# A change to a kernel

A Trainium2 kernel in raw Bass. Each change is traced through the code before it is run; then its result is given, and at the end why.

## The kernel

This version passes the check below. Parts that the changes do not touch are left out, as marked.

~~~python
import concourse.bass as bass
from concourse import mybir
from contextlib import ExitStack
def gated_block(nc, x, token_ids, ctx_w, g_xattn, g_ffn, gate_w, gate_b, val_w, val_b, out_w, out_b, out):
    f32, f16, bf16 = mybir.dt.float32, mybir.dt.float16, mybir.dt.bfloat16
    i32, u32 = mybir.dt.int32, mybir.dt.uint32
    ALU, ACT, AX = mybir.AluOpType, mybir.ActivationFunctionType, mybir.AxisListType
    P = 128
    B, S, D = x.shape
    N = B * S
    E = ctx_w.shape[0]
    KD = D // P
    H = gate_w.shape[1] // KD
    TILES = N // P
    UNITS = TILES + E - 1
    COLS = N // P
    PER_EXPERT = 25000 // E
    HC = H // D
    G = H // P
    EPS = 1e-5
    MAGIC = 12582912.0
    H_SCALE, W_SCALE, GU_SCALE = 64.0, 256.0, 4.0
    QMAX = 127.0
    CEIL = MAGIC * P
    OFF = 2 * N
    XG, XT = 5, 4
    MEAN, RSTD, TOKEN, ROW = D, D + 1, D + 2, D + 3
    XR = 8
    EARLY = 3
    BEFORE_EARLY = UNITS - 3
    W_SLOT = 6
    GAMMA_SLOT = (4, 8, 12)
    PAIRS = 3 * G // 2
    x_rows = x.rearrange("b s d -> (b s) d")
    out_rows = out.rearrange("b s d -> (b s) d")
    tok_v = token_ids.rearrange("b (q c) -> (b q) c", c=COLS)
    x1_rows = nc.dram_tensor("x1_rows", (N, ROW), f32, kind="Internal").ap()
    ctx = ExitStack()
    with ctx:
        def sb(name, shape, dt):
            return ctx.enter_context(nc.sbuf_tensor(name, shape, dt))
        def sem(name):
            return ctx.enter_context(nc.semaphore(name))
# ... lines 44 to 72 left out
        tanh_g = sb("tanh_g", [P, 2], f32)
        y_scale = sb("y_scale", [P, 1], f32)
        abs_sum = sb("abs_sum", [P, PAIRS], f32)
        gam = sb("gam", [P, 3], f32)
        inv_gam = sb("inv_gam", [P, 3], f32)
        out_gam = sb("out_gam", [P, 1], f32)
# ... lines 79 to 103 left out
        row_hot = turned[:, :, :].rearrange("p a b -> p (a b)").rearrange("p (c r) -> p c r", r=P)
        unit_hot = gu_sb[:, 0:COLS * UNITS].bitcast(f16).rearrange("p (k c u) -> p k c u", k=2, c=COLS)
        def areas_of(region):
            at = 0
            def area(n, dt=f32):
                nonlocal at
                v = region[:, at:at + n]
                at += n
                assert at <= region.shape[1]
                return v if dt == f32 else v.bitcast(dt)
            return area
        area = areas_of(raw_flat[:, 0:2 * G * D])
        bias_g, bias_v, bias_o = area(H), area(H), area(D)
        g_sb = area(2 * 2 * D).rearrange("p (b d) -> p b d", b=2)
        v_sb = area(2 * 2 * D).rearrange("p (b d) -> p b d", b=2)
        x1_in = area(XR * ROW).rearrange("p (b d) -> p b d", b=XR)
        xn = area(D)
        xq = area(D)
        xi = area(D // 2, bf16)
        xiT = area(D, bf16).rearrange("p (b k m) -> p b k m", b=2, m=P)
        y_out = area(2 * D).rearrange("p (b d) -> p b d", b=2)
        sc = area(16 * TILES).rearrange("p (t k) -> p t k", k=16)
        row_at = area(XT)
        area = areas_of(w_both[:, :])
        z = area(2 * H).rearrange("p (b d) -> p b d", b=2)
        zq = area(H)
        zi = area(H // 2, bf16)
        ziT = area(H // 2, bf16).rearrange("p (h m) -> p h m", m=P)
        banks = ctx.enter_context(nc.psum_tensor("banks", [P, 8, D], f32))
        bank = [banks[:, i, :] for i in range(8)]
        hT_ps, a_ps, guT_ps, y_ps = bank[0:4]
        small = bank[6]
        prefix_ps = small[:, 0:(COLS + 1) * E]
        perm_ps = small[:, 128:128 + UNITS]
        gam_ps = bank[7]
        g_ps = (banks[:, 4:6, :], banks[:, 0:2, :])
        v_ps = banks[:, 6:8, :]
        o_ps = bank[2]
        tok_loaded, gates_loaded = sem("tok_loaded"), sem("gates_loaded")
        ctx_loaded = [sem(f"ctx_loaded{e}") for e in range(E)]
        raw_loaded = [sem(f"raw_loaded{n}") for n in range(12)]
        consts_made, consts32, consts16 = sem("consts_made"), sem("consts32"), sem("consts16")
        mask_made, prefix_done, hot_made, perm_done = sem("mask_made"), sem("prefix_done"), sem("hot_made"), sem("perm_done")
        route_step, gather_ready, scatter_ready, experts_ready = (
            sem("route_step"), sem("gather_ready"), sem("scatter_ready"), sem("experts_ready"))
        row_loaded, named = [sem(f"row_loaded{n}") for n in range(XT)], sem("named")
        unit_hot_made, silu_first = sem("unit_hot_made"), sem("silu_first")
        whi_made, wlo_made = sem("whi_made"), sem("wlo_made")
        tanh_made, yscale_made = sem("tanh_made"), sem("yscale_made")
        gathered = [sem(f"gathered{n}") for n in range(XG)]
# ... lines 154 to 158 left out
        a_done, silu_made, gu_made = sem("a_done"), sem("silu_made"), sem("gu_made")
        guT_done, guThi_made, guTlo_made = sem("guT_done"), sem("guThi_made"), sem("guTlo_made")
        y_done, x1_made = sem("y_done"), sem("x1_made")
        abs_summed, gam_done, gam_step, gam_made = sem("abs_summed"), sem("gam_done"), sem("gam_step"), sem("gam_made")
        rounded, signed = sem("rounded"), sem("signed")
        bias_loaded = sem("bias_loaded")
        x1_loaded = [sem(f"x1_loaded{n}") for n in range(XT)]
        xn_made, x_step, xs_made, xq_made, xi_made, x_turned = (
            sem("xn_made"), sem("x_step"), sem("xs_made"), sem("xq_made"), sem("xi_made"), sem("x_turned"))
        g_done, v_done, g_made, v_made, s_made, z_made, z_last = (
            sem("g_done"), sem("v_done"), sem("g_made"), sem("v_made"), sem("s_made"), sem("z_made"), sem("z_last"))
# ... lines 170 to 172 left out
        xs2_made, zs2_made, outgam_made, bias_scaled = sem("xs2_made"), sem("zs2_made"), sem("outgam_made"), sem("bias_scaled")
        o_done, o_made, biased, stored = sem("o_done"), sem("o_made"), sem("biased"), [sem("stored0"), sem("stored1")]
        block = ctx.enter_context(nc.Block())
        def flat(ap):
            return ap.rearrange("p a b -> p (a b)")
        @block.sync
        def _(sp):
            sp.dma_start(tok[:, :], tok_v).then_inc(tok_loaded, 16)
            for e in range(E):
                sp.dma_start(flat(raw[:, 2 * G + KD * e:2 * G + KD * (e + 1), :]), ctx_w[e, :, :]).then_inc(ctx_loaded[e], 16)
            sp.dma_start(gates[:, 0:1], g_xattn.partition_broadcast(P)).then_inc(gates_loaded, 16)
            sp.dma_start(gates[:, 1:2], g_ffn.partition_broadcast(P)).then_inc(gates_loaded, 16)
            for q in range(XG):
                sp.wait_ge(gathered[q], 16)
            for n in range(12):
                if n >= XG:
                    sp.wait_ge(gathered[n % XG], 16 * (n // XG + 1))
                m, q = n // 4, n % 4
                if n == 8:
                    sp.wait_ge(whi_made, E * KD // 2)
                    sp.wait_ge(wlo_made, E * KD // 2)
                w = (gate_w, val_w, out_w)[m]
                sp.dma_start(flat(raw[:, m * G + 4 * q:m * G + 4 * q + 4, :]), w[:, q * H:(q + 1) * H]).then_inc(raw_loaded[n], 16)
            sp.wait_ge(signed, G)
            sp.dma_start(bias_g, gate_b.partition_broadcast(P)).then_inc(bias_loaded, 16)
            sp.dma_start(bias_v, val_b.partition_broadcast(P)).then_inc(bias_loaded, 16)
            sp.dma_start(bias_o, out_b.partition_broadcast(P)).then_inc(bias_loaded, 16)
            def stored_units(count):
                for n in range(2):
                    sp.wait_ge(scattered[n], 16 * ((count + 1 - n) // 2))
            def load_rows(t):
                if t >= XT:
                    sp.wait_ge(xn_made, t - XT + 1)
                if t >= XR:
                    sp.wait_ge(o_made, t - XR + 1)
                sp.dma_start(x1_in[:, t % XR, :], x1_rows[t * P:(t + 1) * P, :]).then_inc(x1_loaded[t % XT], 16)
            def load_tokens(t):
                if t >= XT:
                    sp.wait_ge(stored[t % 2], 16 * ((t - XT) // 2 + 1))
                sp.dma_start(row_at[:, t % XT:t % XT + 1], x1_rows[t * P:(t + 1) * P, TOKEN:ROW],
                             allow_slow_non_contiguous=True).then_inc(row_loaded[t % XT], 16)
            def turn_x(t):
                sp.wait_ge(xi_made, t + 1)
                if t >= 2:
                    sp.wait_ge(v_done, 2 * (t - 1))
                sp.dma_start_transpose(xiT[:, t % 2, :, :], xi).then_inc(x_turned, 16)
            def turn_z(t, half):
                sp.wait_ge(zi_made[half], t + 1)
                if t >= 1:
                    sp.wait_ge(z_read[half], t)
                sp.dma_start_transpose(ziT[:, half * G // 2:(half + 1) * G // 2, :],
                                       zi[:, half * H // 2:(half + 1) * H // 2]).then_inc(z_turned[half], 16)
            stored_units(BEFORE_EARLY)
            for t in range(EARLY):
                load_rows(t)
                load_tokens(t)
            turn_x(0)
            turn_x(1)
            stored_units(UNITS)
            for t in range(EARLY, XT):
                load_rows(t)
                load_tokens(t)
            for t in range(TILES + 1):
                if 3 <= t < TILES - 1:
                    load_tokens(t + 1)
                if t >= 1:
                    turn_z(t - 1, 0)
                    turn_z(t - 1, 1)
                if t + 2 < TILES:
# ... lines 242 to 244 left out
            for n in range(2):
                sp.wait_ge(stored[n], 16 * TILES // 2)
        @block.gpsimd
        def _(pool):
# ... lines 249 to 251 left out
            nc.gpsimd.memset(before16[:, :], 1.0).then_inc(consts_made, 1)
            pool.wait_ge(consts_made, 1)
            nc.gpsimd.affine_select(out=before16[:, :], in_=before16[:, :], compare_op=ALU.is_gt, fill=0.0,
                                    base=0, pattern=[[1, P]], channel_multiplier=-1).then_inc(consts16, 1)
            nc.gpsimd.memset(ident32[:, :], 0.0).then_inc(consts_made, 1)
            pool.wait_ge(consts_made, 2)
            nc.gpsimd.affine_select(out=ident32[:, :], in_=ident32[:, :], compare_op=ALU.not_equal, fill=1.0,
                                    base=0, pattern=[[-1, P]], channel_multiplier=1).then_inc(consts_made, 1)
            for ap, pattern, first, step in ((iota_unit, [[P, UNITS]], 0, 0), (iota_id, [[1, COLS]], 1, COLS),
                                             (iota_place, [[P, UNITS]], 0, 1), (iota_col, [[1, P]], 0, 0)):
                nc.gpsimd.iota(ap, pattern=pattern, base=first, channel_multiplier=step,
                               allow_small_or_imprecise_dtypes=True).then_inc(consts32, 1)
            for ap, value in ((halves[:, 0:1], -0.5), (halves[:, 1:2], EPS),
                              (magic[:, 0:1], MAGIC), (magic[:, 1:2], -MAGIC), (ones32[:, :], 1.0)):
                nc.gpsimd.memset(ap, value).then_inc(consts32, 1)
            pool.wait_ge(consts_made, 3)
            nc.gpsimd.tensor_copy(ident16[:, :], ident32[:, :]).then_inc(consts16, 1)
            def gather(j):
                if j >= XG:
                    pool.wait_ge(x1_made, j - XG + 1)
                nc.gpsimd.indirect_dma_start(
                    out=xg[:, j % XG, :], out_offset=None, in_=x_rows,
                    in_offset=bass.IndirectOffsetOnAxis(ap=gather_at[:, j:j + 1], axis=0)).then_inc(gathered[j % XG], 16)
            def scatter(j):
                if j == 0:
                    pool.wait_ge(scatter_ready, 1)
                if j == BEFORE_EARLY:
                    for t in range(EARLY):
                        pool.wait_ge(x1_loaded[t], 16)
                        pool.wait_ge(row_loaded[t], 16)
                pool.wait_ge(named, j + 1)
                pool.wait_ge(x1_ready, j + 1)
                nc.gpsimd.indirect_dma_start(
                    out=x1_rows, out_offset=bass.IndirectOffsetOnAxis(ap=scatter_at[:, j:j + 1], axis=0),
# ... lines 286 to 288 left out
            def rstd_of(var, to, kind, stats, n, made):
                pool.wait_ge(stats, n + 1)
                if n:
                    pool.wait_ge(made, n)
                eps = var_eps[:, kind:kind + 1]
                nc.gpsimd.tensor_tensor(eps, var, halves[:, 1:2], ALU.add).then_inc(eps_added, 1)
                eps_adds[0] += 1
                pool.wait_ge(eps_added, eps_adds[0])
                nc.gpsimd.tensor_tensor(to, eps, halves[:, 0:1], ALU.pow).then_inc(made, 1)
            def unit_rstd(j):
                rstd_of(mean_var[:, 1:2], rstd[:, :], 0, unit_aggr, j, rstd_made)
            def x1_rstd(j):
                column = x1_sb[:, j % 2, RSTD:RSTD + 1]
                rstd_of(column, column, 1, x1_stats, j, x1_ready)
                nc.gpsimd.tensor_copy(x1_sb[:, j % 2, TOKEN:ROW].bitcast(u32), gather_at[:, j:j + 1]).then_inc(named, 1)
            def round_pair(p):
                m = p // (G // 2)
                if p % (G // 2) == 0:
                    pool.wait_ge(gam_made, m + 1)
                    for q in range(4):
                        pool.wait_ge(raw_loaded[4 * m + q], 16)
                w = flat(raw[:, 2 * p:2 * p + 2, :])
                nc.gpsimd.tensor_scalar(w, w, inv_gam[:, m:m + 1], magic[:, 0:1], ALU.mult, ALU.add).then_inc(rounded, 1)
            pool.wait_ge(consts32, 10)
            pool.wait_ge(gather_ready, 1)
            for j in range(XG):
                gather(j)
# ... lines 316 to 328 left out
            def unshift_z(t):
                pool.wait_ge(zq_made[0], t + 1)
                if t >= 1:
                    pool.wait_ge(z_turned[0], 16 * t)
                nc.gpsimd.tensor_scalar(zi[:, 0:H // 2], zq[:, 0:H // 2], magic[:, 1:2], one[:, 0:1],
                                        ALU.add, ALU.mult).then_inc(zi_made[0], 1)
            def z_pair(t, c, width=2 * D):
                pool.wait_ge(s_made, 2 * t + c + 1)
                pool.wait_ge(v_made, 2 * t + c + 1)
                nc.gpsimd.tensor_tensor(z[:, t % 2, 2 * D * c:2 * D * c + width], g_sb[:, c, 0:width],
                                        v_sb[:, c, 0:width], ALU.mult).then_inc(z_made, 1)
            def add_bias(t):
                pool.wait_ge(xn_made, t + 1)
                v = x1_in[:, t % XR, 0:D]
                nc.gpsimd.tensor_tensor(v, v, bias_o, ALU.add).then_inc(biased, 1)
            def store(t):
                pool.wait_ge(o_made, t + 1)
                n = t % XT
                nc.gpsimd.indirect_dma_start(
                    out=out_rows, out_offset=bass.IndirectOffsetOnAxis(ap=row_at[:, n:n + 1].bitcast(u32), axis=0),
                    in_=y_out[:, t % 2, :], in_offset=None).then_inc(stored[t % 2], 16)
            pool.wait_ge(bias_scaled, 1)
            add_bias(0)
            add_bias(1)
            pool.wait_ge(y_done, UNITS)
            for t in range(TILES):
                if t >= 1:
                    z_pair(t - 1, 1)
                if t >= 3:
                    store(t - 3)
                if 1 <= t < TILES - 1:
                    add_bias(t + 1)
                if t >= 1:
                    unshift_z(t - 1)
                z_pair(t, 0)
            z_pair(TILES - 1, 1, D)
            for t in range(TILES - 3, TILES):
                store(t)
        @block.tensor
        def _(pe):
            pe.wait_ge(consts16, 3)
            pe.wait_ge(mask_made, 1)
            mask_flat = flat(mask[:, :, :])
            nc.tensor.matmul(prefix_ps, before16[:, :], mask_flat, start=True, stop=False)
            for s in range(1, COLS + 1):
                last = nc.tensor.matmul(prefix_ps[:, s * E:], ones16[:, :], mask_flat[:, 0:(COLS + 1 - s) * E],
                                        start=False, stop=(s == COLS))
            last.then_inc(prefix_done, 1)
            pe.wait_ge(unit_hot_made, 1)
            for c in range(COLS):
                pe.wait_ge(hot_made, c + 1)
                last = nc.tensor.matmul(perm_ps, row_hot[:, c, :], unit_hot[:, 1, c, :],
                                        start=(c == 0), stop=(c == COLS - 1))
            last.then_inc(perm_done, 1)
            def turn_h(j):
                pe.wait_ge(h_made, j + 1)
                for k in range(KD):
                    last = nc.tensor.transpose(hT_ps[:, k * P:(k + 1) * P], h_sb[:, k * P:(k + 1) * P], ident32[:, :])
                last.then_inc(hT_done, 1)
            def expert_of(j):
                return pe.value_load(expert_row[0:1, bass.ds(j, 1)], min_val=0, max_val=(E - 1) * KD)
            def product(acc, hi, lo, e4, experts=None, between=None):
                if experts is not None:
                    pe.wait_ge(whi_made, experts * KD // 2)
                for i, (a, w) in enumerate(((hi, w_hi), (lo, w_hi), (hi, w_lo))):
                    if i == 2 and experts is not None:
                        pe.wait_ge(wlo_made, experts * KD // 2)
                    if i == 1 and between is not None:
                        between()
                    for k in range(KD):
                        last = nc.tensor.matmul(acc[:, :], a[:, k * P:(k + 1) * P], flat(w[:, bass.ds(e4 + k, 1), :]),
                                                start=(k == 0 and i == 0), stop=(k == KD - 1 and i == 2))
                return last
            def turn_gu(j):
                pe.wait_ge(gu_made, j + 1)
                for k in range(KD):
                    last = nc.tensor.transpose(guT_ps[:, k * P:(k + 1) * P], gu_sb[:, k * P:(k + 1) * P], ident32[:, :])
                last.then_inc(guT_done, 1)
            def slot(j, before=True, unit=True, after=True):
                if before:
                    turn_gu(j - 1)
                if unit:
                    e4 = expert_of(j)
                    pe.wait_ge(hTlo_made, j + 1)
                    product(a_ps, hT_hi, hT_lo, e4, j + 1 if isinstance(j, int) and j < E else None).then_inc(a_done, 1)
                if after:
                    turn_h(j + 1)
                if before:
                    e4 = expert_of(j - 1)
                    pe.wait_ge(guTlo_made, j)
                    if not (isinstance(j, int) and j == 1):
                        pe.wait_ge(x1_made, j - 1)
                    product(y_ps, guT_hi, guT_lo, e4).then_inc(y_done, 1)
            def sum_gamma(m):
                pe.wait_ge(abs_summed, G // 2 * (m + 1))
                pe.wait_ge(consts32, 10)
                if m:
                    pe.wait_ge(gam_made, m)
                of = slice(G // 2 * m, G // 2 * (m + 1))
                nc.tensor.matmul(gam_ps[:, of], ones32[:, :], abs_sum[:, of], start=True, stop=True).then_inc(gam_done, 1)
            turn_h(0)
            pe.wait_ge(experts_ready, 1)
            slot(0, before=False)
            for j in range(1, GAMMA_SLOT[2] + 1):
                slot(j)
                if j in GAMMA_SLOT:
                    sum_gamma(GAMMA_SLOT.index(j))
            with pe.Fori(GAMMA_SLOT[2] + 1, UNITS - 1) as j:
                slot(j)
            slot(UNITS - 1, after=False)
            def gate(t, c, start=False):
                n = 2 * t + c
                if not start:
                    pe.wait_ge(g_made, n - 1)
                for b in range(2):
                    for k in range(KD):
                        last = nc.tensor.matmul(g_ps[c][:, b, :], flat(xiT[:, bass.ds(t % 2, 1), k, :]),
                                                tern[:, k * HC + 2 * c + b, :], start=(k == 0), stop=(k == KD - 1))
                last.then_inc(g_done, 1)
            def val(t, c, start=False):
                n = 2 * t + c
                if not start:
                    pe.wait_ge(v_made, n)
                for b in range(2):
                    for k in range(KD):
                        last = nc.tensor.matmul(v_ps[:, b, :], flat(xiT[:, bass.ds(t % 2, 1), k, :]),
                                                tern[:, G + k * HC + 2 * c + b, :], start=(k == 0), stop=(k == KD - 1))
                last.then_inc(v_done, 1)
            def down(t, half, start=False):
                pe.wait_ge(z_turned[half], 16 * (t + 1))
                if half == 0 and start:
                    pe.wait_ge(signed, PAIRS)
                    pe.wait_ge(gu_made, UNITS)
                elif half == 0:
                    pe.wait_ge(o_made, t)
                for k in range(half * G // 2, (half + 1) * G // 2):
                    last = nc.tensor.matmul(o_ps, ziT[:, k, :], tern[:, 2 * G + k, :],
                                            start=(k == 0), stop=(k == G - 1))
                    if k == G // 2 - 1:
                        last.then_inc(z_read[0], 1)
                if half == 1:
                    last.then_inc(z_read[1], 1)
            def ffn_slot(t, downs=True, start=False, start_down=False):
                pe.wait_ge(x_turned, 16 * (t + 1))
                gate(t, 0, start)
                val(t, 0, start)
                if downs:
                    down(t - 2, 0, start_down)
                gate(t, 1, start)
                val(t, 1)
                if downs:
                    down(t - 2, 1)
            turn_gu(UNITS - 1)
            e4 = expert_of(UNITS - 1)
            pe.wait_ge(guTlo_made, UNITS)
            pe.wait_ge(x1_made, UNITS - 1)
            product(y_ps, guT_hi, guT_lo, e4).then_inc(y_done, 1)
            pe.wait_ge(signed, G)
            ffn_slot(0, downs=False, start=True)
            ffn_slot(1, downs=False)
            ffn_slot(2, start_down=True)
            with pe.Fori(3, TILES - 1) as t:
                ffn_slot(t)
            t = TILES - 1
            pe.wait_ge(x_turned, 16 * (t + 1))
            gate(t, 0)
            val(t, 0)
            gate(t, 1)
            val(t, 1)
            for t in range(TILES - 3, TILES):
                down(t, 0)
                down(t, 1)
        @block.scalar
        def _(act):
            act.wait_ge(consts32, 1)
            nc.scalar.activation(tanh_g[:, 0:1], one[:, :], ACT.Silu).then_inc(silu_first, 1)
            def w_high(p):
                if p % 2 == 0:
                    act.wait_ge(ctx_loaded[p // 2], 16)
                nc.scalar.activation(flat(w_hi[:, 2 * p:2 * p + 2, :]), flat(raw[:, 2 * G + 2 * p:2 * G + 2 * p + 2, :]),
                                     ACT.Copy, scale=W_SCALE).then_inc(whi_made, 1)
            for p in range(E * KD // 2):
                w_high(p)
            def h_hi(j):
                act.wait_ge(hT_done, j + 1)
                nc.scalar.activation(hT_hi, hT_ps[:, :], ACT.Copy, scale=H_SCALE).then_inc(hThi_made, 1)
            def silu(j):
                act.wait_ge(a_done, j + 1)
                nc.scalar.activation(gu_sb[:, :], a_ps[:, :], ACT.Silu, scale=1 / (H_SCALE * W_SCALE)).then_inc(silu_made, 1)
            def gu_hi(j):
                act.wait_ge(guT_done, j + 1)
                nc.scalar.activation(guT_hi, guT_ps[:, :], ACT.Copy, scale=GU_SCALE).then_inc(guThi_made, 1)
            def sum_abs(p):
                act.wait_ge(raw_loaded[p // 2], 16)
                if p:
                    act.wait_ge(abs_summed, p)
                nc.scalar.activation(flat(tern[:, 2 * p:2 * p + 2, :]), flat(raw[:, 2 * p:2 * p + 2, :]), ACT.Abs,
                                     accum_out=abs_sum[:, p:p + 1]).then_inc(abs_summed, 1)
            def sign_pair(p):
                act.wait_ge(rounded, p + 1)
                nc.scalar.activation(flat(tern[:, bass.ds(2 * p, 2), :]), flat(raw[:, bass.ds(2 * p, 2), :]), ACT.Sign,
                                     bias=magic[:, 1:2]).then_inc(signed, 1)
            h_hi(0)
            act.wait_ge(gates_loaded, 32)
            act.wait_ge(silu_first, 1)
            nc.scalar.activation(tanh_g[:, :], gates[:, :], ACT.Tanh).then_inc(tanh_made, 1)
            def slot(j, before=True, unit=True, after=True, sums=False, pairs=False):
                if before:
                    gu_hi(j - 1)
                if sums and before:
                    sum_abs(2 * j)
                    sum_abs(2 * j + 1)
                if unit:
                    silu(j)
                if after:
                    h_hi(j + 1)
                if sums and not before:
                    sum_abs(2 * j)
                    sum_abs(2 * j + 1)
                if pairs:
                    for b in range(2):
                        sign_pair(2 * (j - W_SLOT) + b)
# ... lines 551 to 554 left out
            slot(UNITS - 1, after=False)
            def x_round(t, start=False):
                act.wait_ge(xs_made, t + 1)
                if not start:
                    act.wait_ge(xi_made, t)
                nc.scalar.activation(xq, xn, ACT.Identity, scale=flat(sc[:, bass.ds(t, 1), 2:3]),
                                     bias=magic[:, 0:1]).then_inc(xq_made, 1)
            def x_unshift(t, start=False):
                act.wait_ge(xq_made, t + 1)
                if not start:
                    act.wait_ge(x_turned, 16 * t)
                nc.scalar.activation(xi, xq, ACT.Identity, bias=magic[:, 1:2]).then_inc(xi_made, 1)
            def z_round(t, half, start=False):
                act.wait_ge(zs_made, t + 1)
                if not start:
                    act.wait_ge(zi_made[half], t)
                a, b = half * H // 2, (half + 1) * H // 2
                nc.scalar.activation(zq[:, a:b], flat(z[:, bass.ds(t % 2, 1), a:b]), ACT.Identity,
                                     scale=flat(sc[:, bass.ds(t, 1), 12:13]), bias=magic[:, 0:1]).then_inc(zq_made[half], 1)
            def unshift_z(t, start=False):
                act.wait_ge(zq_made[1], t + 1)
                if not start:
                    act.wait_ge(z_turned[1], 16 * t)
                nc.scalar.activation(zi[:, H // 2:H], zq[:, H // 2:H], ACT.Identity, bias=magic[:, 1:2]).then_inc(zi_made[1], 1)
            def silu_gate(t, c):
                act.wait_ge(g_made, 2 * t + c + 1)
                nc.scalar.activation(g_sb[:, c, :], g_sb[:, c, :], ACT.Silu).then_inc(s_made, 1)
            def ffn_slot(t, before=True, start=False, after=True):
                silu_gate(t, 0)
                if before:
                    z_round(t - 1, 0, start)
                    z_round(t - 1, 1, start)
                    unshift_z(t - 1, start)
                silu_gate(t, 1)
                if after:
                    x_round(t + 2)
                    x_unshift(t + 2)
# ... lines 592 to 606 left out
        def _(dve):
            steps = [0]
            def then(ins):
                steps[0] += 1
                ins.then_inc(route_step, 1)
                dve.wait_ge(route_step, steps[0])
# ... lines 613 to 650 left out
            def w_low(p):
                dve.wait_ge(whi_made, p + 1)
                v.scalar_tensor_tensor(flat(w_lo[:, 2 * p:2 * p + 2, :]), flat(raw[:, 2 * G + 2 * p:2 * G + 2 * p + 2, :]), W_SCALE,
                                       flat(w_hi[:, 2 * p:2 * p + 2, :]), ALU.mult, ALU.subtract).then_inc(wlo_made, 1)
            def unit_rows(j):
                return flat(xg[:, bass.ds(j % XG, 1), :])
            def norm(j):
                dve.wait_ge(rstd_made, j + 1)
                v.tensor_scalar(h_sb[:, :], unit_rows(j), mean_var[:, 0:1], rstd[:, 0:1],
                                ALU.subtract, ALU.mult).then_inc(h_made, 1)
            def unit_stats(j):
                dve.wait_ge(gathered[j % XG], j // XG * 16 + 16)
                v.bn_stats(bn6[:, 0, :], unit_rows(j)).then_inc(unit_bn, 1)
                dve.wait_ge(unit_bn, j + 1)
                if j:
                    dve.wait_ge(h_made, j)
                v.bn_aggr(mean_var[:, :], bn6[:, 0, :]).then_inc(unit_aggr, 1)
            def h_low(j):
                dve.wait_ge(hThi_made, j + 1)
                v.scalar_tensor_tensor(hT_lo, hT_ps[:, :], H_SCALE, hT_hi, ALU.mult, ALU.subtract).then_inc(hTlo_made, 1)
            def gu(j):
                dve.wait_ge(silu_made, j + 1)
                v.scalar_tensor_tensor(gu_sb[:, :], a_ps[:, :], 1 / (H_SCALE * W_SCALE), gu_sb[:, :],
                                       ALU.mult, ALU.mult).then_inc(gu_made, 1)
            def gu_low(j):
                dve.wait_ge(guThi_made, j + 1)
                v.scalar_tensor_tensor(guT_lo, guT_ps[:, :], GU_SCALE, guT_hi, ALU.mult, ALU.subtract).then_inc(guTlo_made, 1)
            def x1(j):
                dve.wait_ge(y_done, j + 1)
                if j >= 2:
                    dve.wait_ge(scattered[j % 2], 16 * (j // 2))
                v.scalar_tensor_tensor(x1_sb[:, j % 2, 0:D], y_ps[:, :], y_scale[:, 0:1], xg[:, j % XG, :],
                                       ALU.mult, ALU.add).then_inc(x1_made, 1)
            def x1_bn_stats(j):
                dve.wait_ge(x1_made, j + 1)
                v.bn_stats(bn6[:, 1, :], x1_sb[:, j % 2, 0:D]).then_inc(x1_bn, 1)
            def x1_aggr(j):
                dve.wait_ge(x1_bn, j + 1)
                v.bn_aggr(x1_sb[:, j % 2, MEAN:MEAN + 2], bn6[:, 1, :]).then_inc(x1_stats, 1)
            def gamma(m):
                dve.wait_ge(gam_done, m + 1)
                v.tensor_reduce(gam_sum[:, m:m + 1], gam_ps[:, G // 2 * m:G // 2 * (m + 1)], AX.X, ALU.add).then_inc(gam_step, 1)
                dve.wait_ge(gam_step, 2 * m + 1)
                v.tensor_scalar(gam[:, m:m + 1], gam_sum[:, m:m + 1], 1 / (H * D), 1e-5, ALU.mult, ALU.max).then_inc(gam_step, 1)
                dve.wait_ge(gam_step, 2 * m + 2)
                v.reciprocal(inv_gam[:, m:m + 1], gam[:, m:m + 1]).then_inc(gam_made, 1)
            def padding_before():
                then(v.tensor_tensor(padding, ceiled, prefix_ps[:, COLS * E:(COLS + 1) * E], ALU.subtract))
                for k in range(1, E):
                    v.tensor_scalar(shift[:, k - 1, :], iota_unit, base[:, k:k + 1], padding[:, k - 1:k], ALU.is_ge, ALU.mult)
                then(v.tensor_scalar(absent, perm_ps, 0.5, float(OFF), ALU.is_lt, ALU.mult))
                then(v.tensor_tensor(place_of, iota_place, absent, ALU.add))
            def scatter_places():
                for k in range(1, E - 1):
                    then(v.tensor_tensor(place_of, place_of, shift[:, k - 1, :], ALU.subtract))
                v.tensor_tensor(scatter_at[:, :], place_of, shift[:, E - 2, :], ALU.subtract).then_inc(scatter_ready, 1)
# ... lines 707 to 716 left out
            dve.wait_ge(tanh_made, 1)
            v.tensor_scalar(y_scale[:, :], tanh_g[:, 0:1], 1 / (GU_SCALE * W_SCALE), None, ALU.mult).then_inc(yscale_made, 1)
            dve.wait_ge(yscale_made, 1)
            for j in range(UNITS):
# ... lines 721 to 745 left out
                if j in GAMMA_SLOT:
                    gamma(GAMMA_SLOT.index(j))
            def col(t, k):
                return sc[:, t, k:k + 1]
            def tile_norm(t):
                dve.wait_ge(x1_loaded[t % XT], 16 * (t // XT + 1))
                if t >= 1:
                    dve.wait_ge(xq_made, t)
                of = x1_in[:, t % XR, :]
                v.tensor_scalar(xn, of[:, 0:D], of[:, MEAN:MEAN + 1], of[:, RSTD:RSTD + 1],
                                ALU.subtract, ALU.mult).then_inc(xn_made, 1)
            def x_max(t):
                dve.wait_ge(xn_made, t + 1)
                v.tensor_reduce(col(t, 0), xn, AX.X, ALU.max, apply_absolute_value=True).then_inc(x_step, 1)
            def x_gamma(t):
                dve.wait_ge(x_step, 2 * t + 1)
                v.tensor_scalar(col(t, 1), col(t, 0), 1e-5, 1 / QMAX, ALU.max, ALU.mult).then_inc(x_step, 1)
            def x_scales(t):
                dve.wait_ge(x_step, 2 * t + 2)
                v.reciprocal(col(t, 2), col(t, 1)).then_inc(xs_made, 1)
                v.tensor_scalar(col(t, 3), gam[:, 0:1], col(t, 1), None, ALU.mult).then_inc(xs2_made, 1)
                v.tensor_scalar(col(t, 4), gam[:, 1:2], col(t, 1), None, ALU.mult).then_inc(xs2_made, 1)
            def pre_gate(t, c):
                n = 2 * t + c
                if c == 0:
                    dve.wait_ge(xs2_made, 2 * (t + 1))
                dve.wait_ge(g_done, n + 1)
                if n >= 2:
                    dve.wait_ge(z_made, n - 1)
                v.scalar_tensor_tensor(g_sb[:, c, :], flat(g_ps[c]), col(t, 3), bias_g[:, 2 * c * D:2 * (c + 1) * D],
                                       ALU.mult, ALU.add).then_inc(g_made, 1)
            def pre_val(t, c):
                n = 2 * t + c
                dve.wait_ge(v_done, n + 1)
                if n >= 2:
                    dve.wait_ge(z_made, n - 1)
                v.scalar_tensor_tensor(v_sb[:, c, :], flat(v_ps), col(t, 4), bias_v[:, 2 * c * D:2 * (c + 1) * D],
                                       ALU.mult, ALU.add).then_inc(v_made, 1)
            def z_max(t, c):
                dve.wait_ge(z_made, 2 * t + c + 1)
                v.tensor_reduce(col(t, 5 + c), z[:, t % 2, 2 * D * c:2 * D * (c + 1)], AX.X, ALU.max,
                                apply_absolute_value=True).then_inc(zmax_made, 1)
            def z_max_both(t):
                dve.wait_ge(zmax_made, 2 * t + 2)
                v.tensor_scalar(col(t, 9), col(t, 5), col(t, 6), 1e-5, ALU.max, ALU.max).then_inc(z_step, 1)
            def z_gamma(t):
                dve.wait_ge(z_step, 2 * t + 1)
                v.tensor_scalar(col(t, 11), col(t, 9), 1 / QMAX, None, ALU.mult).then_inc(z_step, 1)
            def z_scales(t):
                dve.wait_ge(z_step, 2 * t + 2)
                v.reciprocal(col(t, 12), col(t, 11)).then_inc(zs_made, 1)
                v.tensor_tensor(col(t, 13), col(t, 11), out_gam[:, 0:1], ALU.mult).then_inc(zs2_made, 1)
            def finish(t):
                dve.wait_ge(z_read[1], t + 1)
                dve.wait_ge(biased, t + 1)
                dve.wait_ge(zs2_made, t + 1)
                dve.wait_ge(row_loaded[t % XT], 16 * (t // XT + 1))
                if t >= 2:
                    dve.wait_ge(stored[t % 2], 16 * (t // 2))
                v.scalar_tensor_tensor(y_out[:, t % 2, :], o_ps, col(t, 13), x1_in[:, t % XR, 0:D],
                                       ALU.mult, ALU.add).then_inc(o_made, 1)
            tile_norm(0)
            x_max(0)
            x_gamma(0)
            x_scales(0)
            x1(UNITS - 2)
            gu_low(UNITS - 1)
            x1_bn_stats(UNITS - 2)
            tile_norm(1)
            x_max(1)
            x1_aggr(UNITS - 2)
            dve.wait_ge(bias_loaded, 48)
            v.tensor_scalar(bias_o, bias_o, tanh_g[:, 1:2], None, ALU.mult).then_inc(bias_scaled, 1)
            v.tensor_tensor(out_gam[:, :], gam[:, 2:3], tanh_g[:, 1:2], ALU.mult).then_inc(outgam_made, 1)
            x_gamma(1)
            x_scales(1)
            x1(UNITS - 1)
            x1_bn_stats(UNITS - 1)
            dve.wait_ge(outgam_made, 1)
            x1_aggr(UNITS - 1)
            for t in range(TILES):
                pre_gate(t, 0)
                if t >= 1:
                    z_max(t - 1, 1)
                    z_max_both(t - 1)
                    z_gamma(t - 1)
                    z_scales(t - 1)
                pre_val(t, 0)
                if t + 2 < TILES:
                    tile_norm(t + 2)
                    x_max(t + 2)
                    x_gamma(t + 2)
                pre_gate(t, 1)
                if t + 2 < TILES:
                    x_scales(t + 2)
                z_max(t, 0)
                pre_val(t, 1)
                if 2 <= t < TILES - 1:
                    finish(t - 2)
            t, last = TILES - 1, slice(D, 2 * D)
            dve.wait_ge(s_made, 2 * TILES)
            dve.wait_ge(v_made, 2 * TILES)
            v.tensor_tensor(z[:, t % 2, H - D:H], g_sb[:, 1, last], v_sb[:, 1, last], ALU.mult).then_inc(z_last, 1)
            finish(t - 2)
            dve.wait_ge(z_last, 1)
            z_max(t, 1)
            z_max_both(t)
            z_gamma(t)
            z_scales(t)
            finish(t - 1)
            for half in range(2):
                dve.wait_ge(zq_made[half], TILES)
                dve.wait_ge(z_turned[half], 16 * t)
                v.tensor_scalar(zi[:, half * H // 2:(half + 1) * H // 2], zq[:, half * H // 2:(half + 1) * H // 2],
                                -MAGIC, None, ALU.add).then_inc(zi_made[half], 1)
            finish(t)
_INS = ["x", "itok_BxS_13_99985", "ctx_2048", "g_xattn", "g_ffn", "L0_ffn_gate_w", "L0_ffn_gate_b",
        "L0_ffn_val_w", "L0_ffn_val_b", "L0_ffn_out_w", "L0_ffn_out_b"]
def kernel(**inputs):
# ... lines 865 to 869 left out
    for name in _INS:
# ... lines 871 to 878 left out
        args.append(nc.dram_tensor(f"in_{name}", a.shape, mybir.dt.from_np(a.dtype), kind="ExternalInput").ap())
    out = nc.dram_tensor("out_0", inputs["x"].shape, mybir.dt.float32, kind="ExternalOutput").ap()
# ... lines 881 to 883 left out
~~~

## The check

Each version is built for the chip and then run in the instruction-level simulator with its race detector on. The run must end, and the outputs must be finite and agree with the reference within bounds. A version can fail by a data race, a semaphore race, a deadlock, NaN or inf, wrong values, a read of memory that it has not written, or a refusal by the build. The simulator fills memory that was never written with NaN and refuses most reads of bytes that still belong to an earlier tile. The race detector takes semaphore waits and drains, with what follows from them, as order. Queue order serves between TensorE's matmuls and transposes, except in the row-tile case below; on another engine it does not order a compute instruction's write after an earlier compute instruction's read, whatever the distance. It also counts as data races, when nothing orders them, two engines on one PSUM bank and 32-partition quadrant, reads included; two matmuls from different row tiles of one tiling mode into one bank and quadrant; and two Pool instructions in which different Q7 cores both read or both write the same 16 partitions, the cores being counted from each operand's start partition. A wait on an engine's compute instruction covers its earlier compute instructions. Most reads of SBUF or PSUM bytes last written under another tensor's name are refused, padding included.

## Change 1, to the kernel above

~~~diff
--- before.py
+++ after.py
@@ -27,7 +27,7 @@
     MEAN, RSTD, TOKEN, ROW = D, D + 1, D + 2, D + 3
     XR = 8
     EARLY = 3
-    BEFORE_EARLY = UNITS - 3
+    BEFORE_EARLY = 14
     W_SLOT = 6
     GAMMA_SLOT = (4, 8, 12)
     PAIRS = 3 * G // 2
@@ -113,17 +113,17 @@
                 return v if dt == f32 else v.bitcast(dt)
             return area
         area = areas_of(raw_flat[:, 0:2 * G * D])
+        x1_in = area(XR * ROW).rearrange("p (b d) -> p b d", b=XR)
+        xq = area(D)
+        xi = area(D // 2, bf16)
+        xiT = area(D, bf16).rearrange("p (b k m) -> p b k m", b=2, m=P)
+        sc = area(16 * TILES).rearrange("p (t k) -> p t k", k=16)
+        row_at = area(XT)
+        x_frees = 6
         bias_g, bias_v, bias_o = area(H), area(H), area(D)
         g_sb = area(2 * 2 * D).rearrange("p (b d) -> p b d", b=2)
         v_sb = area(2 * 2 * D).rearrange("p (b d) -> p b d", b=2)
-        x1_in = area(XR * ROW).rearrange("p (b d) -> p b d", b=XR)
-        xn = area(D)
-        xq = area(D)
-        xi = area(D // 2, bf16)
-        xiT = area(D, bf16).rearrange("p (b k m) -> p b k m", b=2, m=P)
         y_out = area(2 * D).rearrange("p (b d) -> p b d", b=2)
-        sc = area(16 * TILES).rearrange("p (t k) -> p t k", k=16)
-        row_at = area(XT)
         area = areas_of(w_both[:, :])
         z = area(2 * H).rearrange("p (b d) -> p b d", b=2)
         zq = area(H)
@@ -136,9 +136,8 @@
         prefix_ps = small[:, 0:(COLS + 1) * E]
         perm_ps = small[:, 128:128 + UNITS]
         gam_ps = bank[7]
-        g_ps = (banks[:, 4:6, :], banks[:, 0:2, :])
-        v_ps = banks[:, 6:8, :]
-        o_ps = bank[2]
+        ring = [banks[:, 4:6, :], banks[:, 6:8, :], banks[:, 0:2, :]]
+        o_ps, xn = bank[2], bank[3]
         tok_loaded, gates_loaded = sem("tok_loaded"), sem("gates_loaded")
         ctx_loaded = [sem(f"ctx_loaded{e}") for e in range(E)]
         raw_loaded = [sem(f"raw_loaded{n}") for n in range(12)]
@@ -193,10 +192,6 @@
                     sp.wait_ge(wlo_made, E * KD // 2)
                 w = (gate_w, val_w, out_w)[m]
                 sp.dma_start(flat(raw[:, m * G + 4 * q:m * G + 4 * q + 4, :]), w[:, q * H:(q + 1) * H]).then_inc(raw_loaded[n], 16)
-            sp.wait_ge(signed, G)
-            sp.dma_start(bias_g, gate_b.partition_broadcast(P)).then_inc(bias_loaded, 16)
-            sp.dma_start(bias_v, val_b.partition_broadcast(P)).then_inc(bias_loaded, 16)
-            sp.dma_start(bias_o, out_b.partition_broadcast(P)).then_inc(bias_loaded, 16)
             def stored_units(count):
                 for n in range(2):
                     sp.wait_ge(scattered[n], 16 * ((count + 1 - n) // 2))
@@ -222,10 +217,15 @@
                     sp.wait_ge(z_read[half], t)
                 sp.dma_start_transpose(ziT[:, half * G // 2:(half + 1) * G // 2, :],
                                        zi[:, half * H // 2:(half + 1) * H // 2]).then_inc(z_turned[half], 16)
+            sp.wait_ge(signed, x_frees)
             stored_units(BEFORE_EARLY)
             for t in range(EARLY):
                 load_rows(t)
                 load_tokens(t)
+            sp.wait_ge(signed, G)
+            sp.dma_start(bias_g, gate_b.partition_broadcast(P)).then_inc(bias_loaded, 16)
+            sp.dma_start(bias_v, val_b.partition_broadcast(P)).then_inc(bias_loaded, 16)
+            sp.dma_start(bias_o, out_b.partition_broadcast(P)).then_inc(bias_loaded, 16)
             turn_x(0)
             turn_x(1)
             stored_units(UNITS)
@@ -347,15 +347,16 @@
                 nc.gpsimd.indirect_dma_start(
                     out=out_rows, out_offset=bass.IndirectOffsetOnAxis(ap=row_at[:, n:n + 1].bitcast(u32), axis=0),
                     in_=y_out[:, t % 2, :], in_offset=None).then_inc(stored[t % 2], 16)
-            pool.wait_ge(bias_scaled, 1)
-            add_bias(0)
-            add_bias(1)
             pool.wait_ge(y_done, UNITS)
             for t in range(TILES):
                 if t >= 1:
                     z_pair(t - 1, 1)
                 if t >= 3:
                     store(t - 3)
+                if t == 1:
+                    pool.wait_ge(bias_scaled, 1)
+                    add_bias(0)
+                    add_bias(1)
                 if 1 <= t < TILES - 1:
                     add_bias(t + 1)
                 if t >= 1:
@@ -436,22 +437,20 @@
             with pe.Fori(GAMMA_SLOT[2] + 1, UNITS - 1) as j:
                 slot(j)
             slot(UNITS - 1, after=False)
-            def gate(t, c, start=False):
-                n = 2 * t + c
+            def gate(t, n, c, pair, start=False):
                 if not start:
-                    pe.wait_ge(g_made, n - 1)
+                    pe.wait_ge(v_made, n - 1)
                 for b in range(2):
                     for k in range(KD):
-                        last = nc.tensor.matmul(g_ps[c][:, b, :], flat(xiT[:, bass.ds(t % 2, 1), k, :]),
+                        last = nc.tensor.matmul(ring[pair][:, b, :], flat(xiT[:, bass.ds(t % 2, 1), k, :]),
                                                 tern[:, k * HC + 2 * c + b, :], start=(k == 0), stop=(k == KD - 1))
                 last.then_inc(g_done, 1)
-            def val(t, c, start=False):
-                n = 2 * t + c
+            def val(t, n, c, pair, start=False):
                 if not start:
-                    pe.wait_ge(v_made, n)
+                    pe.wait_ge(g_made, n)
                 for b in range(2):
                     for k in range(KD):
-                        last = nc.tensor.matmul(v_ps[:, b, :], flat(xiT[:, bass.ds(t % 2, 1), k, :]),
+                        last = nc.tensor.matmul(ring[pair][:, b, :], flat(xiT[:, bass.ds(t % 2, 1), k, :]),
                                                 tern[:, G + k * HC + 2 * c + b, :], start=(k == 0), stop=(k == KD - 1))
                 last.then_inc(v_done, 1)
             def down(t, half, start=False):
@@ -468,14 +467,14 @@
                         last.then_inc(z_read[0], 1)
                 if half == 1:
                     last.then_inc(z_read[1], 1)
-            def ffn_slot(t, downs=True, start=False, start_down=False):
+            def ffn_slot(t, third, downs=True, start=False, start_down=False):
                 pe.wait_ge(x_turned, 16 * (t + 1))
-                gate(t, 0, start)
-                val(t, 0, start)
+                gate(t, 2 * t, 0, third, start)
+                val(t, 2 * t, 0, (third + 1) % 3, start)
                 if downs:
                     down(t - 2, 0, start_down)
-                gate(t, 1, start)
-                val(t, 1)
+                gate(t, 2 * t + 1, 1, (third + 2) % 3, start)
+                val(t, 2 * t + 1, 1, third)
                 if downs:
                     down(t - 2, 1)
             turn_gu(UNITS - 1)
@@ -484,17 +483,18 @@
             pe.wait_ge(x1_made, UNITS - 1)
             product(y_ps, guT_hi, guT_lo, e4).then_inc(y_done, 1)
             pe.wait_ge(signed, G)
-            ffn_slot(0, downs=False, start=True)
-            ffn_slot(1, downs=False)
-            ffn_slot(2, start_down=True)
-            with pe.Fori(3, TILES - 1) as t:
-                ffn_slot(t)
+            ffn_slot(0, 0, downs=False, start=True)
+            ffn_slot(1, 1, downs=False)
+            ffn_slot(2, 2, start_down=True)
+            with pe.Fori(1, TILES // 3) as r:
+                for third in range(3):
+                    ffn_slot(3 * r + third, third)
             t = TILES - 1
             pe.wait_ge(x_turned, 16 * (t + 1))
-            gate(t, 0)
-            val(t, 0)
-            gate(t, 1)
-            val(t, 1)
+            gate(t, 2 * t, 0, 0)
+            val(t, 2 * t, 0, 1)
+            gate(t, 2 * t + 1, 1, 2)
+            val(t, 2 * t + 1, 1, 0)
             for t in range(TILES - 3, TILES):
                 down(t, 0)
                 down(t, 1)
@@ -772,14 +772,14 @@
                 dve.wait_ge(g_done, n + 1)
                 if n >= 2:
                     dve.wait_ge(z_made, n - 1)
-                v.scalar_tensor_tensor(g_sb[:, c, :], flat(g_ps[c]), col(t, 3), bias_g[:, 2 * c * D:2 * (c + 1) * D],
+                v.scalar_tensor_tensor(g_sb[:, c, :], flat(ring[(4 * t + 2 * c) % 3]), col(t, 3), bias_g[:, 2 * c * D:2 * (c + 1) * D],
                                        ALU.mult, ALU.add).then_inc(g_made, 1)
             def pre_val(t, c):
                 n = 2 * t + c
                 dve.wait_ge(v_done, n + 1)
                 if n >= 2:
                     dve.wait_ge(z_made, n - 1)
-                v.scalar_tensor_tensor(v_sb[:, c, :], flat(v_ps), col(t, 4), bias_v[:, 2 * c * D:2 * (c + 1) * D],
+                v.scalar_tensor_tensor(v_sb[:, c, :], flat(ring[(4 * t + 2 * c + 1) % 3]), col(t, 4), bias_v[:, 2 * c * D:2 * (c + 1) * D],
                                        ALU.mult, ALU.add).then_inc(v_made, 1)
             def z_max(t, c):
                 dve.wait_ge(z_made, 2 * t + c + 1)
@@ -794,7 +794,7 @@
             def z_scales(t):
                 dve.wait_ge(z_step, 2 * t + 2)
                 v.reciprocal(col(t, 12), col(t, 11)).then_inc(zs_made, 1)
-                v.tensor_tensor(col(t, 13), col(t, 11), out_gam[:, 0:1], ALU.mult).then_inc(zs2_made, 1)
+                v.tensor_scalar(col(t, 13), col(t, 11), out_gam[:, 0:1], None, ALU.mult).then_inc(zs2_made, 1)
             def finish(t):
                 dve.wait_ge(z_read[1], t + 1)
                 dve.wait_ge(biased, t + 1)
@@ -804,42 +804,52 @@
                     dve.wait_ge(stored[t % 2], 16 * (t // 2))
                 v.scalar_tensor_tensor(y_out[:, t % 2, :], o_ps, col(t, 13), x1_in[:, t % XR, 0:D],
                                        ALU.mult, ALU.add).then_inc(o_made, 1)
-            tile_norm(0)
-            x_max(0)
-            x_gamma(0)
-            x_scales(0)
             x1(UNITS - 2)
             gu_low(UNITS - 1)
             x1_bn_stats(UNITS - 2)
+            tile_norm(0)
+            x_max(0)
+            x1_aggr(UNITS - 2)
+            x_gamma(0)
+            x_scales(0)
             tile_norm(1)
             x_max(1)
-            x1_aggr(UNITS - 2)
-            dve.wait_ge(bias_loaded, 48)
-            v.tensor_scalar(bias_o, bias_o, tanh_g[:, 1:2], None, ALU.mult).then_inc(bias_scaled, 1)
-            v.tensor_tensor(out_gam[:, :], gam[:, 2:3], tanh_g[:, 1:2], ALU.mult).then_inc(outgam_made, 1)
             x_gamma(1)
             x_scales(1)
             x1(UNITS - 1)
             x1_bn_stats(UNITS - 1)
+            dve.wait_ge(bias_loaded, 48)
+            v.tensor_tensor(out_gam[:, :], gam[:, 2:3], tanh_g[:, 1:2], ALU.mult).then_inc(outgam_made, 1)
+            x1_aggr(UNITS - 1)
             dve.wait_ge(outgam_made, 1)
-            x1_aggr(UNITS - 1)
             for t in range(TILES):
                 pre_gate(t, 0)
+                pre_val(t, 0)
+                if t == 0:
+                    v.tensor_scalar(bias_o, bias_o, tanh_g[:, 1:2], None, ALU.mult).then_inc(bias_scaled, 1)
                 if t >= 1:
                     z_max(t - 1, 1)
+                if 1 <= t < TILES - 2:
+                    tile_norm(t + 2)
+                if t >= 1:
                     z_max_both(t - 1)
                     z_gamma(t - 1)
+                if 1 <= t < TILES - 2:
+                    x_max(t + 2)
+                if t >= 1:
                     z_scales(t - 1)
-                pre_val(t, 0)
-                if t + 2 < TILES:
-                    tile_norm(t + 2)
-                    x_max(t + 2)
+                if 1 <= t < TILES - 2:
                     x_gamma(t + 2)
                 pre_gate(t, 1)
-                if t + 2 < TILES:
+                if 1 <= t < TILES - 2:
                     x_scales(t + 2)
                 z_max(t, 0)
                 pre_val(t, 1)
+                if t == 0:
+                    tile_norm(2)
+                    x_max(2)
+                    x_gamma(2)
+                    x_scales(2)
                 if 2 <= t < TILES - 1:
                     finish(t - 2)
             t, last = TILES - 1, slice(D, 2 * D)
~~~

### Trace

1. The hunks in order.
 - `BEFORE_EARLY` becomes 14.
 - The areas of `raw_flat` are reordered: `x1_in`, `xq`, `xi`, `xiT`, `sc`, `row_at` come first, with `x_frees = 6`. `xn` loses its SBUF area.
 - `ring` replaces `g_ps`/`v_ps`: banks 4-5, 6-7, 0-1. `o_ps, xn = bank[2], bank[3]`.
 - SP: the bias loads move after the early row loads; a new wait `signed >= x_frees` comes first.
 - Pool: `add_bias(0)` and `add_bias(1)` move into the `t == 1` trip, with the `bias_scaled` wait.
 - PE: `gate`/`val` take `n` and `pair` and swap waits (`v_made`, `g_made`); the loop is unrolled by three.
 - DVE: `pre_gate`/`pre_val` read `ring`; `z_scales` uses `tensor_scalar`; the tail after the last units and the tile loop are reordered.

2. Sizes. `banks` is `[P, 8, D]` f32, and `z` in two halves of `2 * D` gives H = 4D. With 2 KiB banks, D = 512, KD = 4, H = 2048, G = 16, PAIRS = 24, ROW = 515. `setup_inputs` is not printed. The new loop `Fori(1, TILES // 3)`, followed by t = TILES-1 with pair 0, fits TILES = 16: r = 1..4 gives t = 3..14, then t = 15.

3. Do the early areas fit what six sign pairs free? 8*515 = 4120, plus 512, 256, 512, 16*16 = 256 and 4, gives 5660 words. Six pairs of `2 * D` = 1024 words give 6144. 5660 is below 6144, and `signed >= 6` means pairs 0 to 5 have been read by `sign_pair`. The rest (2048 + 2048 + 512 + 2048 + 2048 + 1024 = 9728) ends at 15388, below 2*G*D = 16384, all freed by `signed >= 16`. Closed.

4. Is unit 14 late enough for tiles 0 to 2? Scatter rows are compact places (`place_of` less the shifts), while units are padded per expert. Each expert change can add at most one unit. Compact row 383 therefore sits in unit 2 + (E-1) at the latest, which is 5 for E = 4 (ctx_w must fit G/KD = 4 experts). 14 is past that. Scatter 14 in turn waits for `x1_loaded[0..2]` and `row_loaded`, and SP needs only `signed >= 6` and scatters 0 to 13. Pairs 4 and 5 are signed in slot `W_SLOT` + 2 = 8. The Pool's order of rounding is left out (lines 316 to 328), but the need is earlier than the old `signed >= G`. No cycle shows.

5. Ring waits. `gate` n is allocation 2n and `val` n is 2n+1, on pair index mod 3. The former user of the gate's pair is allocation 2n-3, `val` n-2, released at `v_made >= n-1`: matches. For `val` n it is allocation 2n-2, `gate` n-1, released at `g_made >= n`: matches. First trip: gate 0 on banks 4-5, val 0 on 6-7, gate 1 on 0-1 (`start`), val 1 on 4-5 after `g_made >= 1`. In t = 1, gate 2 takes 6-7 after `v_made >= 1`. DVE index `(4 * t + 2 * c) % 3`: t = 4, c = 1 gives 0; PE `third` = 1 gives (1+2)%3 = 0. Last t = 15: 60 % 3 = 0, equal to the literal 0.

6. Old contents of banks 0-1 at the start of the FFN: `a_ps` was last read by `gu(UNITS-1)`, before `gu_made`, on which `turn_gu(UNITS-1)` waited. Bank 0's last reader, `h_low`, lies before `hTlo_made`, on which the unit product waited. Closed by those waits.

7. `xn` in bank 3: is its new home empty when first written? The unpacking `hT_ps, a_ps, guT_ps, y_ps = bank[0:4]` makes `y_ps` bank 3 too, the same bytes on all 128 partitions. Legality is fine: `tensor_scalar` writes fp32 to PSUM, and `tensor_reduce` and the ScalarE activation read it. The question is the order.
 DVE tail: `x1(UNITS - 2)` reads `y_ps` and raises `x1_made` to UNITS-1. `gu_low(UNITS - 1)` raises `guTlo_made` to UNITS. `x1_bn_stats(UNITS - 2)` follows, then `tile_norm(0)` writes `xn`, `x_max(0)` reads it, `tile_norm(1)` writes it again, and only afterwards does `x1(UNITS - 1)` wait for `y_done` and read `y_ps`.
 PE tail: `pe.wait_ge(guTlo_made, UNITS)`, `pe.wait_ge(x1_made, UNITS - 1)`, then `product(y_ps, guT_hi, guT_lo, e4)`, twelve matmuls into bank 3.
 Both PE waits are met by DVE instructions ahead of `tile_norm(0)`, so the last product may begin while `tile_norm(0)` is still to come.

8. Could a wait in `tile_norm(0)` close that? It waits for `x1_loaded[0] >= 16`, a load made after unit 13 was scattered, long before the last product. The `xq_made` wait applies only for t >= 1. `x_max(0)` waits on `xn_made`, a DVE count. For `tile_norm(1)`, `xq_made >= 1` comes from ScalarE's `x_round(0)`, which itself reads `xn` in bank 3 after `xs_made`; nothing there depends on `y_done`. In the other direction the PE has no wait on `xn_made`, `x_step` or `xq_made` before the product. So DVE writes and reads, and ScalarE's read, are unordered against the PE's accumulation in one bank and all four quadrants. The Trainium skill's PSUM page says two engines on one bank and quadrant at once collide and that hardware does not arbitrate.

9. Values would suffer too: `x1(UNITS - 1)` reads `y_ps` after `tile_norm(1)` was issued into the same bytes, so the sum and the normalised rows overwrite each other. That is a consequence of the same fault, and the missing order is met first.

10. Remaining places. `add_bias` in trip 1: `bias_scaled` is raised in DVE trip 0 after `pre_val(0, 0)`, which needs no `biased`; `finish(0)` comes in trip 2, after the Pool's trip 1. `out_gam` as a pointer scalar is f32 `[P, 1]`, legal, and `outgam_made` is waited for before the loop. `bn6[:, 1, :]` is rewritten after `x1_aggr(UNITS - 2)`; `x_scales(0)` waits on `x_gamma(0)`, which comes after that aggregate, so it is covered.

11. Weighing: areas, ring, loads and bias order hold. The placement of `xn` on `y_ps`'s bank does not hold: the last product and `tile_norm(0)`/`tile_norm(1)` lack any order on every schedule. The forecast is a data race on PSUM bank 3, ahead of any comparison of values.

Verdict before the run: it fails with a data race (chance of passing: 4 in 100).

### Result

The version failed with a data race.

~~~text
PsumBankConflict: PSUM bank conflict (core 0): PE WRITE(banks) and the earlier DVE WRITE(banks) both use PSUM bank 3, partitions 0-31, and nothing orders them: the earlier instruction is DVE instruction #238 and engine PE is only synchronized with DVE instructions through #236.
Prior Instruction I-4912 : DVE TensorScalarPtr wait:S[x1_loaded0]>=16 out=[dt.float32@banks_set+1536:[[4096, 128], [1, 512]]] in=[dt.float32@raw_set:[[24576, 128], [1, 512]], dt.float32@raw_set+512:[[24576, 128], [1, 1]], dt.float32@raw_set+513:[[24576, 128], [1, 1]]] op0=AluOpType.subtract reverse0=False op1=AluOpType.mult reverse1=False apply_transpose=False is_tensor_scalar_addr=False is_scalar_tensor_tensor=False is_tensor_tensor_scan=False negate_second_output=False  update:S[xn_made]++1
Current Instruction I-3462 :  PE Matmult out=[dt.float32@banks_set+1536:[[4096, 128], [1, 512]]] in=[dt.float16@w_both_set:R[PE_tmp_3460][[16384, 128], [1, 512]], dt.float16@turned_set+1024:[[2048, 128], [1, 128]]] start_tensor_calc=True stop_tensor_calc=False tile_size=(128, 128) tile_position=(0, 0) 
~~~

## Trying a fix

Step 7 found this. DVE #238 is `tile_norm(0)` writing `xn` at banks+1536, bank 3; the PE write there is `product(y_ps, ...)`, synchronized only through #236, `gu_low(UNITS - 1)`. Removing `xn` from bank 3 also preserves `y_ps` until `x1(UNITS - 1)`; it then needs signed SBUF space.

~~~diff
--- before.py
+++ after.py
@@ -115,4 +115,5 @@
         area = areas_of(raw_flat[:, 0:2 * G * D])
         x1_in = area(XR * ROW).rearrange("p (b d) -> p b d", b=XR)
+        xn = area(D)
         xq = area(D)
         xi = area(D // 2, bf16)
@@ -120,5 +121,5 @@
         sc = area(16 * TILES).rearrange("p (t k) -> p t k", k=16)
         row_at = area(XT)
-        x_frees = 6
+        x_frees = 7
         bias_g, bias_v, bias_o = area(H), area(H), area(D)
         g_sb = area(2 * 2 * D).rearrange("p (b d) -> p b d", b=2)
@@ -138,5 +139,5 @@
         gam_ps = bank[7]
         ring = [banks[:, 4:6, :], banks[:, 6:8, :], banks[:, 0:2, :]]
-        o_ps, xn = bank[2], bank[3]
+        o_ps = bank[2]
         tok_loaded, gates_loaded = sem("tok_loaded"), sem("gates_loaded")
         ctx_loaded = [sem(f"ctx_loaded{e}") for e in range(E)]
~~~

With `xn` in SBUF, bank 3 serves only `y_ps` at the tail. The early areas grow from 5660 to 6172 words, past six pairs (6144) but inside seven (7168); the total is 15900 of 16384. `xi` and `xiT` stay 32-byte aligned at words 5144 and 5400. The seventh sign falls in slot 9, before unit 14. The left-out Pool rounding order and a fault hidden in the new ring or tail are the remaining risks; a pass is likely. Chance of passing: 84 in 100.

The patched version passed the check.

The pass bears out the cause: with `xn` back in SBUF, no DVE or ScalarE access to it shares a bank with the last product. The patch cures the fault, though it was not run on a chip. It gives up `xn`'s place in PSUM and holds the early row loads for one more sign pair. The forecast's slot 9 rests on left-out lines that choose the slots in which `sign_pair` is called. No run tested the ring or the `add_bias` move alone.

## Why change 1 failed

The deciding rule is that two engines may not use one PSUM bank and quadrant without order between them. It comes from the check and from the Trainium skill's PSUM page. Before the change, `xn` had its own SBUF area, so normalising rows early did not touch bank 3.

A chip would be harmed too: that page reports error 1004 and dropped or wrong data when such accesses overlap, and the bytes themselves are shared.

The trace in hindsight. Step 7 decided it, and step 8 excluded `x1_loaded` and `xq_made` as cover; both hold.

The sums recount: 5660 against 6144 and 15388 against 16384 in the failing version, and the ring indices at t = 4 and 15. With `xn` in SBUF the patched version has 6172 against 7168, and 15900 against 16384.

The spoiled values of step 9 were not compared, since the run ended at the race, and which operand is spoiled depends on the schedule; the patched version does not have that fault, since `xn` no longer shares bytes with `y_ps`. TILES = 16 in step 2 is inferred, because `setup_inputs` is not printed. Step 4 left the Pool's rounding order to omitted lines. The patched version passed in the simulator with `BEFORE_EARLY = 14`, the ring and the `add_bias` move kept, and showed no fault in them. Its early load waits for seven signs, so the run says nothing of six as a sufficient count.

To carry over. When a change moves a buffer into a PSUM bank, find every use of that bank's quadrants by another engine, earlier or later in the code, and check that waits or drains order it against each access to the buffer. Where the bytes are shared, check also that each value is read before the next write to them.
